# A change to a kernel

A Trainium2 kernel in Tile for eight cores. Each change is traced through the code before it is run; then its result is given, and at the end why.

## The inputs

From the reference program:

~~~python
kernel_name = 'mk_recurrent_d2_jaxref_r8_8caf19'
~~~

The reference program's inputs, by name, type and shape, before any split over the cores:

~~~text
L0_attn_x: bfloat16 [16, 256, 128]
L0_attn_W_w: bfloat16 [384, 128]
L0_attn_W_b: bfloat16 [384]
L0_attn_proj_w: bfloat16 [128, 128]
L0_attn_proj_b: bfloat16 [128]
L0_attn_ln_g: bfloat16 [128]
L0_attn_ln_b: bfloat16 [128]
L0_attn_rpb: bfloat16 [511, 16]
L0_ffn_gate_W: bfloat16 [128, 8]
L0_ffn_gate_b: bfloat16 [8]
L0_ffn_W1: bfloat16 [8, 128, 512]
L0_ffn_b1: bfloat16 [8, 512]
L0_ffn_W2: bfloat16 [8, 512, 128]
L0_ffn_b2: bfloat16 [8, 128]
L1_attn_W_Q: bfloat16 [128, 128]
L1_attn_W_K: bfloat16 [128, 128]
L1_attn_W_V: bfloat16 [128, 128]
L1_ffn_Wr: bfloat16 [128, 8]
L1_ffn_rb: bfloat16 [8]
L1_ffn_W1: bfloat16 [8, 128, 256]
L1_ffn_W2: bfloat16 [8, 256, 128]
L1_ffn_W3: bfloat16 [8, 128, 256]
L1_ffn_Ws1: bfloat16 [128, 256]
L1_ffn_Ws2: bfloat16 [256, 128]
L1_ffn_Ws3: bfloat16 [128, 256]
~~~

## The kernel

This version passes the check below. Parts that the changes do not touch are left out, as marked.

~~~python
import numpy as np
import ml_dtypes
from contextlib import ExitStack
import concourse.bass as bass
import concourse.tile as tile
from concourse import mybir
F32 = mybir.dt.float32
F16 = mybir.dt.float16
BF = mybir.dt.bfloat16
AF = mybir.ActivationFunctionType
ALU = mybir.AluOpType
AX = mybir.AxisListType
PERM = np.arange(256).reshape(128, 2).T.reshape(256)
def input_shard_spec():
    return {"L0_attn_x": (("core_a", "core_b", "hbm"), None, None)}
def _constants():
    p = np.arange(128)
    ident = np.eye(128, dtype=np.float32)
    flip = np.eye(128, dtype=np.float32)[::-1].copy()
    upper = (p[:, None] <= p[None, :]).astype(np.float32)
    cb1 = np.concatenate([ident, flip, upper], axis=1).astype(ml_dtypes.bfloat16)
    n = PERM.astype(np.float64)
# ... lines 23 to 26 left out
    power = np.arange(256, dtype=np.float64) / 512.0
    scale = scale_vec[None, :] ** power[:, None]
    inv_freq = 1.0 / 10000.0 ** (np.arange(64, dtype=np.float64) / 64)
    sinus = np.arange(256, dtype=np.float64)[:, None] * inv_freq[None, :]
    rep = lambda a: np.repeat(a, 2, axis=-1).T[:, PERM]
    tabs = [np.cos(sinus) * scale, np.sin(sinus) * scale, np.cos(sinus) / scale, np.sin(sinus) / scale]
    tabs = np.concatenate([rep(a) for a in tabs], axis=1).astype(np.float16)
    iota = (np.arange(1024) + 1.0).astype(np.float16).reshape(1, 1024)
    masks = np.stack([((p % 32) // 8 == m) for m in range(4)], axis=1)
    prior = np.broadcast_to(np.arange(8, 0, -1), (128, 8))
    eoff = np.broadcast_to(128 * np.arange(8), (128, 8))
    scol = p[:, None] + 1 + 128 * np.arange(8)[None, :]
    ecol = np.broadcast_to(np.arange(8), (128, 8))
    heads = p[:, None] // 8 == np.arange(16)[None, :]
    cf = np.concatenate([masks, prior, eoff, scol, ecol, heads], axis=1).astype(np.float32)
    blk = (np.arange(1024)[None, :] // 128 == np.arange(8)[:, None]).astype(ml_dtypes.bfloat16)
    return cb1, decay, tabs, iota, cf, blk
def kernel(tc, ins, outs):
# ... lines 45 to 49 left out
    with ExitStack() as st:
        st.enter_context(nc.allow_non_contiguous_dma(reason="small parameter loads"))
        st.enter_context(nc.allow_low_precision(reason="bf16 activations"))
        wp = st.enter_context(tc.tile_pool(name="weights", bufs=1))
        sp = st.enter_context(tc.tile_pool(name="work", bufs=2))
        dp = st.enter_context(tc.tile_pool(name="dram", bufs=1, space=bass.MemoryType.DRAM))
        pbig = st.enter_context(tc.tile_pool(name="pbig", bufs=1, space=bass.MemoryType.PSUM))
        pps = st.enter_context(tc.tile_pool(name="pps", bufs=1, space=bass.MemoryType.PSUM))
        turn = {}
        def rt(shape, dt, name, tag, bufs=2):
            k = turn[tag] = turn.get(tag, -1) + 1
            return sp.tile(shape, dt, name=name, tag=f"{tag}_{k % bufs}", bufs=1)
        def big():
            k = turn["big"] = turn.get("big", -1) + 1
            return pbig.tile([128, 1024], F32, name="big", tag=f"big{k % 2}", bufs=1)
        free_banks = [0, 1, 2, 3]
        def ps(dt=F32, hold=False, shape=None):
            k = free_banks.pop(0)
            t = pps.tile(shape or [128, 512 if dt == F32 else 1024], dt, name="ps", tag=f"ps{k}", bufs=1)
            if not hold:
                free_banks.append(k)
                return t
            return t, k
        def give(k):
            free_banks.append(k)
        V, S, G, T = nc.vector, nc.scalar, nc.gpsimd, nc.tensor
# ... lines 76 to 79 left out
        xs = [wp.tile([128, 2, 128], BF, name=f"xs{b}") for b in range(2)]
        cb = wp.tile([128, 384], BF, name="cb")
        ident, flip, upper = cb[:, 0:128], cb[:, 128:256], cb[:, 256:384]
        ww = wp.tile([128, 3, 128], BF, name="ww")
        rp = wp.tile([128, 2, 16], BF, name="rp")
        cf = wp.tile([128, 52], F32, name="cf")
        hm, prior, eoff, scol = cf[:, 0:4], cf[:, 4:12], cf[:, 12:20], cf[:, 20:28]
        wb3 = wp.tile([128, 3], BF, name="wb3")
        gw = wp.tile([128, 8], BF, name="gw")
        iot = wp.tile([128, 1024], F16, name="iot")
        pw = wp.tile([128, 128], BF, name="pw")
        rowp = wp.tile([128, 128], BF, name="rowp")
        blk = wp.tile([128, 1024], BF, name="blk")
        b1 = wp.tile([128, 512], BF, name="b1")
        w1 = wp.tile([128, 8, 512], BF, name="w1")
        w2 = wp.tile([128, 8, 4, 128], BF, name="w2")
        b2 = wp.tile([128, 1024], BF, name="b2")
        wq = wp.tile([128, 128], BF, name="wq")
        wk = wp.tile([128, 128], BF, name="wk")
        wv = wp.tile([128, 128], BF, name="wv")
        wr = wp.tile([128, 8], BF, name="wr")
        tabs = wp.tile([128, 1024], F16, name="tabs")
        dec = wp.tile([128, 512], BF, name="dec")
        m1 = wp.tile([128, 9, 256], BF, name="m1")
        m3 = wp.tile([128, 9, 256], BF, name="m3")
        m2 = wp.tile([128, 9, 2, 128], BF, name="m2")
        EB = wp.tile([128, 16, 256], BF, name="EB")
        erd = dp.tile([16, 384], BF, name="erd")
        rtd = dp.tile([256, 4096], BF, name="rtd")
        ER = wp.tile([16, 384], BF, name="ER")
# ... lines 110 to 112 left out
        def bcast_load(q, name, src, n):
            t = wp.tile([128, n], BF, name=name)
            q(out=t[:], in_=src.rearrange("(o d) -> o d", o=1).broadcast_to([128, n]))
            return t
        MS = tc.manual_schedule
        ET = mybir.EngineType
        with MS(engines={ET.SP}):
# ... lines 120 to 123 left out
            ld(out=cf[:], in_=cf_d[:])
            gb = bcast_load(ld, "gb", ins["L0_ffn_gate_b"], 8)
        sld(out=cb[:], in_=cb_d[:])
        sld(out=wb3[:], in_=ins["L0_attn_W_b"].rearrange("(s p) -> p s", p=128))
# ... lines 128 to 133 left out
        ones = wp.tile([128, 128], BF, name="ones")
        V.memset(ones[:], 1.0)
        fl = wp.tile([128, 69], BF, name="fl")
        nhalf = wp.tile([128, 4], F32, name="nhalf")
# ... lines 138 to 151 left out
        def normalise(dsts, srcs, mv, rs):
            for i, (dst, src) in enumerate(zip(dsts, srcs)):
                V.tensor_scalar(out=dst, in0=src, scalar1=mv[:, i, 0:1], scalar2=rs[:, i : i + 1], op0=ALU.subtract, op1=ALU.mult)
        two = lambda t: [t[:, i, :] for i in range(2)]
        def evac(eng, dst, src):
            if eng == "v":
                V.tensor_copy(out=dst, in_=src)
            else:
                S.copy(out=dst, in_=src)
        def trans(dst, srcs, eng="v", perm=None):
            p = ps(BF)
            n = len(srcs)
            for i, s in enumerate(srcs):
                T.transpose(p[:, i * 128 : (i + 1) * 128], s, ident if perm is None else perm)
            evac(eng, dst, p[:, 0 : n * 128])
        def trans_nat(dst, srcs, eng, perm=None):
            p = ps(BF)
            for i, s in enumerate(srcs):
                T.transpose(p[:, i * 128 : (i + 1) * 128], s, ident if perm is None else perm)
            evac(eng, dst.rearrange("d (p i) -> d i p", i=2), p[:, 0:256].rearrange("d (i p) -> d i p", i=2))
        bc3 = lambda t, n: t.rearrange("p (o e) -> p o e", o=1).broadcast_to([128, n, 8])
        bl3 = lambda t, n: t.rearrange("p (i o) -> p i o", o=1).broadcast_to([128, n, 8])
        def first_max(lv, n, dst, tag):
            mx = rt([128, n], F32, name="mx", tag=tag + "mx")
            V.reduce_max(out=mx[:], in_=lv, axis=AX.X)
            eq = rt([128, n, 8], F32, name="eq", tag=tag + "eq")
            V.tensor_tensor(out=eq[:], in0=lv, in1=bl3(mx[:], n), op=ALU.is_equal)
            V.tensor_mul(out=eq[:], in0=eq[:], in1=bc3(prior, n))
            pm = rt([128, n], F32, name="pm", tag=tag + "pm")
            V.reduce_max(out=pm[:], in_=eq[:], axis=AX.X)
            V.tensor_tensor(out=dst, in0=eq[:], in1=bl3(pm[:], n), op=ALU.is_equal)
        start_order = MS(engines={ET.DVE, ET.Activation, ET.Pool, ET.PE})
        start_order.__enter__()
        isq = float(1.0 / np.sqrt(128.0))
        G.memset(ER[:, 0:128], 0.0)
        G.memset(fl[:, 68:69], 1.0)
        vs = [wp.tile([128, 2, 16, 9], BF, name=f"vs{b}") for b in range(2)]
        xT = [wp.tile([128, 256], BF, name=f"xT{b}") for b in range(2)]
        xn = [wp.tile([128, 2, 128], BF, name=f"xn{b}") for b in range(2)]
        xnT = [wp.tile([128, 256], BF, name=f"xnT{b}") for b in range(2)]
        xnR = [wp.tile([128, 256], BF, name=f"xnR{b}") for b in range(2)]
        qT = [wp.tile([128, 256], BF, name=f"qT{b}") for b in range(2)]
        km = [[wp.tile([128, 256], BF, name=f"km{m}_{b}") for m in range(4)] for b in range(2)]
        h0 = wp.tile([128, 4, 1024], BF, name="h0")
        scr = wp.tile([128, 1], F32, name="scr")
        S.activation(out=scr[:], in_=ones[:, 0:1], func=AF.Exp)
        zer = wp.tile([128, 512], BF, name="zer")
        V.memset(zer[:], 0.0)
        warm, warm_k = ps(hold=True)
        def fill(n):
            for _ in range(n):
                T.matmul(warm[:], lhsT=ones[:], rhs=zer[:], start=True, stop=True)
        def scores0(b, t):
            s_ps = big()
            if t < 4:
                jj, mm = t // 2, t % 2
                for b2 in range(2):
                    for a in range(2):
                        r = slice(32 * (2 * jj + a), 32 * (2 * jj + a) + 32)
                        o = a * 512 + b2 * 256
                        T.matmul(s_ps[:, o : o + 256], lhsT=km[b][2 * mm + b2][r, 128:256], rhs=qT[b][r, :], start=True, stop=True)
                eb = EBv[:, jj, :, mm]
                pat = dict(a=2, b=2)
            else:
                jj = t - 4
                for m in range(4):
                    for a in range(2):
                        r = slice(32 * (2 * jj + a), 32 * (2 * jj + a) + 32)
                        o = a * 512 + m * 128
                        T.matmul(s_ps[:, o : o + 128], lhsT=km[b][m][r, 0:128], rhs=qT[b][r, 128:256], start=True, stop=True)
                eb = EB[:, 8 * jj : 8 * jj + 8, 0:128].rearrange("p (a b) q -> p a b q", a=2)
                pat = dict(a=2, b=4)
            e = rt([128, 1024], BF, name="e", tag="e", bufs=12)
            S.activation(out=e[:], in_=s_ps[:], func=AF.Exp, scale=isq)
            ev = e[:].rearrange("p (a b q) -> p a b q", **pat)
            E0[b][t] = e
            EBT[b][t] = (ev, eb)
        POOL_T = ((0, 1), (0,))
        EBT = [{}, {}]
        E0 = [{}, {}]
        def mask0(b, t):
            ev, eb = EBT[b][t]
            (G if t in POOL_T[b] else V).tensor_mul(out=ev, in0=ev, in1=eb)
        def keys_queries(b, eng):
            p = ps()
            T.matmul(p[:, 0:256], lhsT=wT[:, 0:128], rhs=xnT[b][:], start=True, stop=True)
            T.matmul(p[:, 256:512], lhsT=wT[:, 128:256], rhs=xnR[b][:], start=True, stop=True)
            if eng == "s":
                S.activation(out=qT[b][:], in_=p[:, 0:256], func=AF.Identity, bias=wbf[:, 0:1])
            else:
                V.tensor_scalar_add(out=qT[b][:], in0=p[:, 0:256], scalar1=wbf[:, 0:1])
            kT = rt([128, 256], BF, name="kT", tag="kT")
            V.tensor_scalar_add(out=kT[:], in0=p[:, 256:512], scalar1=wbf[:, 1:2])
            for m in range(4):
                V.tensor_scalar_mul(out=km[b][m][:], in0=kT[:], scalar1=hm[:, m : m + 1])
        def values(b, eng):
            p = ps()
            for i in range(2):
                T.matmul(p[:, i * 128 : (i + 1) * 128], lhsT=xnR[b][:, i * 128 : (i + 1) * 128], rhs=wT[:, 256:384], start=True, stop=True)
            evac(eng, vs[b][:, :, :, 0:8], p[:, 0:256].rearrange("p (i h d) -> p i h d", i=2, h=16))
        fill(8)
        mv0, rs0 = [], []
        for b in range(2):
            mv, rs = stats(two(xs[b]), "s0")
            mv0.append(mv)
            rs0.append(rs)
        for b in range(2):
            G.memset(vs[b][:, :, :, 8:9], 1.0)
        for c in range(4):
            gld(out=b1[32 * c : 32 * c + 8, :], in_=ins["L0_ffn_b1"])
            gld(out=blk[32 * c : 32 * c + 8, :], in_=blk_d[:])
        wbf = wp.tile([128, 3], F32, name="wbf")
        normalise(two(xn[0]), two(xs[0]), mv0[0], rs0[0])
        V.tensor_copy(out=wbf[:], in_=wb3[:])
        wT = wp.tile([128, 384], BF, name="wT")
        trans(xT[0][:], two(xs[0]), "v")
        trans(wT[:], [ww[:, i, :] for i in range(3)], "s")
        trans_nat(xnT[0][:], two(xn[0]), "s")
        trans_nat(xnR[0][:], two(xn[0])[::-1], "s", flip)
        trans(xT[1][:], two(xs[1]), "v")
        normalise(two(xn[1]), two(xs[1]), mv0[1], rs0[1])
        gps = ps()
        T.matmul(gps[:, 0:8], lhsT=ones[:], rhs=gw[:], start=True, stop=True)
        gc = wp.tile([128, 8], F32, name="gc")
        gh = wp.tile([128, 2, 8], BF, name="gh")
        keys_queries(0, "s")
        rps, rps_k = ps(hold=True)
        T.matmul(rps[0:16, 128:256], lhsT=rp[:, 0, :], rhs=flip, start=True, stop=True)
        T.matmul(rps[0:16, 0:128], lhsT=rp[:, 1, :], rhs=flip, start=True, stop=True)
        fill(4)
        V.scalar_tensor_tensor(out=gc[:], in0=gps[:, 0:8], scalar=-1.0 / 128, in1=gw[:], op0=ALU.mult, op1=ALU.add)
        V.tensor_copy(out=gh[:, 0, :], in_=gc[:])
        V.tensor_sub(out=gh[:, 1, :], in0=gc[:], in1=gh[:, 0, :])
        lps, lps_k = ps(hold=True)
        for i in range(4):
            for k in range(2):
                T.matmul(lps[:, i * 8 : i * 8 + 8], lhsT=xT[i // 2][:, (i % 2) * 128 : (i % 2) * 128 + 128], rhs=gh[:, k, :], start=(k == 0), stop=(k == 1))
        rmx = wp.tile([16, 2], F32, name="rmx")
        V.reduce_max(out=rmx[:, 0:1], in_=rps[0:16, 0:256], axis=AX.X)
        ch = wp.tile([16, 1], F32, name="ch")
        lg = wp.tile([128, 4, 8], F32, name="lg")
        gl = lambda i: V.scalar_tensor_tensor(out=lg[:, i, :], in0=lps[:, i * 8 : i * 8 + 8], scalar=rs0[i // 2][:, i % 2 : i % 2 + 1], in1=gb[:], op0=ALU.mult, op1=ALU.add)
        gl(0)
        V.tensor_scalar(out=ch[:], in0=rmx[:, 0:1], scalar1=rps[0:16, 0:1], scalar2=-0.5, op0=ALU.add, op1=ALU.mult)
        for i in range(1, 4):
            gl(i)
        give(lps_k)
        scores0(0, 0)
        S.activation(out=ER[:, 128:384], in_=rps[0:16, 0:256], func=AF.Exp, bias=ch[:], scale=1.0)
        scores0(0, 1)
        fill(2)
        ecol = cf[:, 28:36]
        m8 = wp.tile([128, 4, 8], F32, name="m8r")
        i8 = wp.tile([128, 4, 8], mybir.dt.uint16, name="i8r")
        for i in range(4):
            V.max(out=m8[:, i, :], in_=lg[:, i, :])
        for i in range(4):
            V.max_index(out=i8[:, i, :], in_max=m8[:, i, :], in_values=lg[:, i, :])
        mk = wp.tile([128, 4, 8], BF, name="mk")
        V.tensor_tensor(out=mk[:], in0=bc3(ecol, 4), in1=i8[:, :, 0:1].broadcast_to([128, 4, 8]), op=ALU.is_equal)
        pe2 = wp.tile([128, 2, 4, 8], F32, name="pe2")
        V.tensor_mul(out=pe2[:, 1], in0=mk[:], in1=bc3(eoff, 4))
        cps = ps()
        for i in range(4):
            for i2 in range(i + 1):
                T.matmul(cps[:, i * 8 : i * 8 + 8], lhsT=(upper if i2 == i else ones[:]), rhs=mk[:, i2, :], start=(i2 == 0), stop=(i2 == i))
        V.tensor_reduce(out=rmx[:, 1:2], in_=rps[0:16, 0:256], axis=AX.X, op=ALU.min)
        give(rps_k)
        rg = wp.tile([16, 2], F32, name="rg")
        V.tensor_scalar_add(out=rg[:], in0=rmx[:], scalar1=ch[:])
        rg2 = wp.tile([16, 2], F32, name="rg2")
        V.tensor_scalar(out=rg2[:], in0=rg[:], scalar1=-80.0, scalar2=30.0, op0=ALU.max, op1=ALU.min)
        V.tensor_tensor(out=rg2[:], in0=rg2[:], in1=rg[:], op=ALU.is_equal)
        V.tensor_mul(out=fl[0:16, 68:69], in0=rg2[:, 0:1], in1=rg2[:, 1:2])
        scores0(0, 2)
        V.tensor_mul(out=pe2[:, 0], in0=cps[:, 0:32].rearrange("p (i e) -> p i e", i=4), in1=mk[:])
        po = wp.tile([128, 2, 4], F32, name="po")
        V.reduce_sum(out=po[:], in_=pe2[:], axis=AX.X)
        slot = wp.tile([128, 4], F32, name="slot")
        V.tensor_add(out=slot[:], in0=po[:, 0, :], in1=po[:, 1, :])
        fill(1)
        give(warm_k)
        trans_nat(xnT[1][:], two(xn[1]), "s")
        trans_nat(xnR[1][:], two(xn[1])[::-1], "s", flip)
        Pd = []
        for i in range(4):
            t = wp.tile([128, 1024], BF, name=f"Pd{i}")
            V.tensor_scalar(out=t[:], in0=iot[:], scalar1=slot[:, i : i + 1], scalar2=None, op0=ALU.is_equal)
            Pd.append(t)
        with MS(engines={ET.SP}):
            ld(out=erd[:], in_=ER[:])
            base = erd[:, 1:257]
            for hh in range(2):
                src = bass.AP(tensor=base.tensor, offset=base.offset + hh * 8 * 384, ap=[[1, 128], [384, 8], [1, 256]])
                ld(out=EB[:, hh * 8 : hh * 8 + 8, :], in_=src)
            for e in range(0, 8, 4):
                ld(out=w2[:, e : e + 4], in_=ins["L0_ffn_W2"][e : e + 4].rearrange("e (p c) d -> p e c d", c=4))
            ld(out=b2[:], in_=ins["L0_ffn_b2"].rearrange("e d -> (e d)").rearrange("(o f) -> o f", o=1).broadcast_to([128, 1024]))
            ld(out=rowp[:], in_=ins["L0_attn_proj_b"].rearrange("(o d) -> o d", o=1).broadcast_to([128, 128]))
            lng = bcast_load(ld, "lng", ins["L0_attn_ln_g"], 128)
            lnb = bcast_load(ld, "lnb", ins["L0_attn_ln_b"], 128)
            ld(out=wq[:], in_=ins["L1_attn_W_Q"])
            ld(out=wk[:], in_=ins["L1_attn_W_K"])
            ld(out=wv[:], in_=ins["L1_attn_W_V"])
            ld(out=wr[:], in_=ins["L1_ffn_Wr"])
            rb = bcast_load(ld, "rb", ins["L1_ffn_rb"], 8)
            ld(out=tabs[:], in_=tabs_d[:])
            ld(out=dec[:], in_=decay_d[:])
            ld(out=m3[:, 0:8, :], in_=ins["L1_ffn_W3"].rearrange("e d h -> d e h"))
            ld(out=m1[:, 0:8, :], in_=ins["L1_ffn_W1"].rearrange("e d h -> d e h"))
            ld(out=m2[:, 0:8], in_=ins["L1_ffn_W2"].rearrange("e (p c) d -> p e c d", c=2))
            ld(out=m3[:, 8, :], in_=ins["L1_ffn_Ws3"])
            ld(out=m1[:, 8, :], in_=ins["L1_ffn_Ws1"])
            ld(out=m2[:, 8], in_=ins["L1_ffn_Ws2"].rearrange("(p c) d -> p c d", c=2))
        xps_k = [ps(hold=True) for _ in range(2)]
        xps = [t for t, _ in xps_k]
        for i in range(4):
            for hf in range(2):
                T.matmul(xps[hf][:], lhsT=xn[i // 2][:, i % 2, :], rhs=Pd[i][:, hf * 512 : hf * 512 + 512], start=(i == 0), stop=(i == 3))
            if i == 1:
                scores0(0, 3)
                scores0(0, 4)
        xe = [wp.tile([128, 512], BF, name=f"xe{hf}") for hf in range(2)]
        evac("v", xe[0][:], xps[0][:])
        evac("v", xe[1][:], xps[1][:])
        for _, k in xps_k:
            give(k)
        scores0(0, 5)
        values(0, "v")
        pob = wp.tile([128, 2, 4], BF, name="pob")
        V.tensor_copy(out=pob[:], in_=po[:])
        V.tensor_scalar(out=fl[:, 64:68], in0=po[:, 0, :], scalar1=128.5, scalar2=None, op0=ALU.is_lt)
        w1v = w1[:].rearrange("p e (q c) -> p e c q", c=4)
        def experts_in(hf, c2):
            hs = slice(hf * 512, hf * 512 + 512)
            hp = big()
            for cc in range(2):
                c = 2 * c2 + cc
                r = slice(32 * c, 32 * c + 8)
                T.matmul(hp[:, cc * 512 : cc * 512 + 512], lhsT=b1[r, :].rearrange("e (q c) -> e c q", c=4)[:, c, :], rhs=blk[r, hs], start=True, stop=True, skip_group_check=True)
            for cc in range(2):
                for e4 in range(4):
                    e = hf * 4 + e4
                    o = cc * 512 + e4 * 128
                    T.matmul(hp[:, o : o + 128], lhsT=w1v[:, e, 2 * c2 + cc, :], rhs=xe[hf][:, e4 * 128 : e4 * 128 + 128], start=False, stop=True, skip_group_check=True)
            S.activation(out=h0[:, 2 * c2 : 2 * c2 + 2, hs], in_=hp[:].rearrange("p (c s) -> p c s", c=2), func=AF.Gelu)
        projT = wp.tile([128, 128], BF, name="projT")
        lng2 = wp.tile([128, 128], BF, name="lng2")
        lnb2 = wp.tile([128, 128], BF, name="lnb2")
        brow = wp.tile([128, 128], BF, name="brow")
        def proj_consts():
            trans(projT[:], [pw[:]], "v")
            yield
            G.tensor_scalar_mul(out=lng2[:], in0=lng[:], scalar1=0.5)
            G.tensor_scalar_mul(out=lnb2[:], in0=lnb[:], scalar1=0.5)
            bps = ps()
            T.matmul(bps[:, 0:128], lhsT=wb3[:, 2:3].broadcast_to([128, 128]), rhs=projT[:], start=True, stop=True)
            V.tensor_add(out=brow[:], in0=bps[:, 0:128], in1=rowp[:])
            yield
        bc = lambda t: t[:].rearrange("p (o d) -> p o d", o=1).broadcast_to([128, 2, 128])
        def project0(xn_, on, gates, dst):
            y, y_k = ps(hold=True)
# ... lines 414 to 428 left out
            for i in range(2):
                V.scalar_tensor_tensor(out=yc[:, i, :], in0=yv[:, i, :], scalar=mv[:, i, 0:1], in1=ga[:, i, :], op0=ALU.subtract, op1=ALU.mult)
            give(y_k)
            yield
            for i in range(2):
                V.scalar_tensor_tensor(out=dst[:, i, :], in0=yc[:, i, :], scalar=rs[:, i : i + 1], in1=gx[:, i, :], op0=ALU.mult, op1=ALU.add)
            yield
        def attention0(b, on):
            o_ps, o_k = ps(hold=True, shape=[128, 2, 2, 8, 9])
            rc = rt([128, 2, 2, 8], F32, name="rc", tag="rc")
            def near(h):
                j, m = h // 4, h % 4
                e0 = E0[b][(j // 2) * 2 + m // 2]
                o0 = (j % 2) * 512 + (m % 2) * 256
                T.matmul(o_ps[:, h // 8, 0, h % 8, :], lhsT=e0[:, o0 : o0 + 128], rhs=vs[b][:, 1, h, :], start=False, stop=True, skip_group_check=True)
                T.matmul(o_ps[:, h // 8, 1, h % 8, :], lhsT=e0[:, o0 + 128 : o0 + 256], rhs=vs[b][:, 1, h, :], start=False, stop=True, skip_group_check=True)
# ... lines 445 to 462 left out
            for jj in range(2):
                cl = rt([128, 2, 8], F32, name="cl", tag="cl")
                V.tensor_scalar(out=cl[:], in0=o_ps[:, jj, :, :, 8], scalar1=1e-17, scalar2=1e35, op0=ALU.max, op1=ALU.min)
                V.tensor_tensor(out=fl[:, 32 * b + 16 * jj : 32 * b + 16 * jj + 16].rearrange("p (i h) -> p i h", i=2), in0=cl[:], in1=o_ps[:, jj, :, :, 8], op=ALU.is_equal)
            give(o_k)
            yield
        def gate(fo_ap, xs_):
            th = rt([128, 256], BF, name="th", tag="th")
            S.activation(out=th[:], in_=fo_ap, func=AF.Tanh, scale=0.5)
            g2 = rt([128, 2, 128], BF, name="g2", tag="g2")
            V.scalar_tensor_tensor(out=g2[:].rearrange("p i d -> p (i d)"), in0=th[:], scalar=1.0, in1=fo_ap, op0=ALU.add, op1=ALU.mult)
            ga = rt([128, 2, 128], BF, name="ga", tag="ga")
            G.tensor_mul(out=ga[:], in0=g2[:], in1=bc(lng2))
            G.tensor_mul(out=g2[:], in0=g2[:], in1=bc(lnb2))
            gx = rt([128, 2, 128], F32, name="gx", tag="gx")
            G.tensor_add(out=gx[:], in0=g2[:], in1=xs_)
            return ga, gx
        x1 = [wp.tile([128, 2, 128], F32, name=f"x1_{b}") for b in range(2)]
        PT = wp.tile([128, 8, 512], BF, name="PT")
        ye = [wp.tile([128, 512], BF, name=f"ye{hf}") for hf in range(2)]
        sl16 = wp.tile([128, 512], F16, name="sl16")
        def places():
            slb = ps()
            for i in range(4):
                for k in range(2):
                    T.matmul(slb[:, i * 128 : i * 128 + 128], lhsT=pob[:, k, i : i + 1].broadcast_to([128, 128]), rhs=ident, start=(k == 0), stop=(k == 1))
            evac("v", sl16[:], slb[:])
            yield
            for e in range(8):
                V.tensor_scalar(out=PT[:, e, :], in0=sl16[:], scalar1=scol[:, e : e + 1], scalar2=None, op0=ALU.is_equal)
                if e % 4 == 3:
                    yield
        def experts_mid(hf):
            yp, y_k = ps(hold=True)
            for e4 in range(4):
                e = hf * 4 + e4
                for c in range(4):
                    T.matmul(yp[:, e4 * 128 : e4 * 128 + 128], lhsT=h0[:, c, e * 128 : e * 128 + 128], rhs=w2[:, e, c, :], start=(c == 0), stop=(c == 3))
                if e4 == 1:
                    yield
            V.tensor_add(out=ye[hf][:], in0=yp[:], in1=b2[:, hf * 512 : hf * 512 + 512])
            give(y_k)
            yield
        def experts_out(b, fo):
            for i in range(2 * b, 2 * b + 2):
                for e in range(8):
                    T.matmul(fo[:, i * 128 : i * 128 + 128], lhsT=PT[:, e, i * 128 : i * 128 + 128], rhs=ye[e // 4][:, (e % 4) * 128 : (e % 4) * 128 + 128], start=(e == 0), stop=(e == 7))
        wrot = wp.tile([128, 2, 128], BF, name="wrot")
        def rotated():
            for i, w in enumerate((wq, wk)):
                src = w[:].rearrange("p (h two) -> p h two", two=2)
                dst = wrot[:, i, :].rearrange("p (h two) -> p h two", two=2)
                G.tensor_scalar_mul(out=dst[:, :, 0], in0=src[:, :, 1], scalar1=-1.0)
                G.tensor_copy(out=dst[:, :, 1], in_=src[:, :, 0])
        m1v = m1[:].rearrange("p e (q c) -> p e c q", c=2)
        m3v = m3[:].rearrange("p e (q c) -> p e c q", c=2)
        n1 = [wp.tile([128, 2, 128], BF, name=f"n1_{b}") for b in range(2)]
        nT = [wp.tile([128, 256], BF, name=f"nT{b}") for b in range(2)]
        wg = [wp.tile([128, 2, 8], F32, name=f"wg{b}") for b in range(2)]
        s1 = [wp.tile([128, 2, 128], BF, name=f"s1_{b}") for b in range(2)]
        xw = [wp.tile([128, 8, 256], BF, name=f"xw{b}") for b in range(2)]
        def norm1(b):
            x1t = two(x1[b])
            mv, rs = stats(x1t, "s1")
            yield
            normalise(two(n1[b]), x1t, mv, rs)
            trans(nT[b][:], two(n1[b]), "s")
            yield
        def route1(b):
            lp = ps()
            for i in range(2):
                T.matmul(lp[:, i * 8 : i * 8 + 8], lhsT=nT[b][:, i * 128 : i * 128 + 128], rhs=wr[:], start=True, stop=True)
            wide = lambda n, dt=F32: rt([128, 2, 8], dt, name=n, tag=n)
            l, lr, m8, ma, df, th = wide("l"), wide("lr"), wide("m8"), wide("ma"), wide("df"), wide("thr")
            i8 = wide("i8", mybir.dt.uint16)
            lv = lp[:, 0:16].rearrange("p (i e) -> p i e", i=2)
            V.scalar_tensor_tensor(out=lr[:], in0=lv, scalar=isq, in1=bc3(rb[:], 2), op0=ALU.mult, op1=ALU.add)
            V.tensor_scalar_mul(out=l[:], in0=lv, scalar1=isq)
            yield
            for i in range(2):
                V.max(out=m8[:, i, :], in_=lr[:, i, :])
            for i in range(2):
                V.max_index(out=i8[:, i, :], in_max=m8[:, i, :], in_values=lr[:, i, :])
            yield
            e2 = rt([128, 2, 2, 8], F32, name="e2", tag="e2")
            V.tensor_tensor(
                out=e2[:], in0=ecol.rearrange("p (a k e) -> p a k e", a=1, k=1).broadcast_to([128, 2, 2, 8]),
                in1=i8[:, :, 0:2].rearrange("p i (k o) -> p i k o", o=1).broadcast_to([128, 2, 2, 8]), op=ALU.is_equal,
            )
            yield
            V.tensor_add(out=ma[:], in0=e2[:, :, 0, :], in1=e2[:, :, 1, :])
            yield
            V.tensor_mul(out=df[:], in0=ma[:], in1=l[:])
            yield
            dl = rt([128, 2], F32, name="dl", tag="dl")
            V.reduce_sum(out=dl[:], in_=df[:], axis=AX.X)
            yield
            V.scalar_tensor_tensor(out=df[:], in0=bl3(dl[:], 2), scalar=-0.5, in1=l[:], op0=ALU.mult, op1=ALU.add)
            S.activation(out=th[:], in_=df[:], func=AF.Tanh)
            V.tensor_scalar_mul(out=ma[:], in0=ma[:], scalar1=0.5)
            yield
            V.scalar_tensor_tensor(out=wg[b][:], in0=th[:], scalar=1.0, in1=ma[:], op0=ALU.add, op1=ALU.mult)
            yield
        def scaled(w_ap, tokens, dst, eng):
            dg = rt([128, 8, 128], BF, name="dg", tag="dg")
            G.affine_select(
                out=dg[:], in_=w_ap.rearrange("p (e o) -> p e o", o=1).broadcast_to([128, 8, 128]),
                compare_op=ALU.is_equal, fill=0.0, base=0, pattern=[[0, 8], [-1, 128]], channel_multiplier=1,
            )
            for hf in range(2):
                p = ps()
                T.matmul(p[:], lhsT=tokens, rhs=dg[:, hf * 4 : hf * 4 + 4, :], start=True, stop=True)
                evac("v" if hf == eng else "s", dst[:, hf * 4 : hf * 4 + 4, :], p[:].rearrange("p (e t) -> p e t", e=4))
        def weigh1(b):
            t = rt([128, 8, 128], BF, name="dg", tag="dg")
            for e in range(8):
                V.tensor_scalar_mul(out=t[:, e, :], in0=n1[b][:, 0, :], scalar1=wg[b][:, 0, e : e + 1])
            p = ps(BF)
            for e in range(8):
                T.transpose(p[:, e * 128 : e * 128 + 128], t[:, e, :], ident)
            S.copy(out=xw[b][:, :, 0:128], in_=p[:].rearrange("p (e t) -> p e t", e=8))
            yield
            scaled(wg[b][:, 1, :], n1[b][:, 1, :], xw[b][:, :, 128:256], 2)
            yield
        qk1 = [[wp.tile([128, 256], BF, name=f"qk{i}_{b}") for i in range(2)] for b in range(2)]
        def rope1(b):
            for i, (w, tab) in enumerate(((wq, qtab), (wk, ktab))):
                p = ps()
                T.matmul(p[:, 0:256], lhsT=w[:], rhs=nT[b][:], start=True, stop=True)
                T.matmul(p[:, 256:512], lhsT=wrot[:, i, :], rhs=nT[b][:], start=True, stop=True)
                t = rt([128, 512], BF, name="qkt", tag="qkt")
                V.tensor_mul(out=t[:], in0=p[:], in1=tab)
                yield
                G.tensor_add(out=qk1[b][i][:], in0=t[:, 0:256], in1=t[:, 256:512])
                yield
        def mix1(b):
            q, k = qk1[b]
            s_ps, s_k = ps(hold=True)
            for i in range(2):
                T.matmul(s_ps[:, i * 256 : i * 256 + 256], lhsT=q[:, i * 128 : i * 128 + 128], rhs=k[:], start=True, stop=True)
            yield
            mx = rt([128, 2], F32, name="mx1", tag="mx1")
            V.reduce_max(out=mx[:], in_=s_ps[:].rearrange("p (i k) -> p i k", i=2), axis=AX.X, negate=True)
            yield
            pe = rt([128, 2, 256], BF, name="pe", tag="pe")
            sm = rt([128, 2], F32, name="sm", tag="sm")
            for i in range(2):
                S.activation(out=pe[:, i, :], in_=s_ps[:, i * 256 : i * 256 + 256], func=AF.Exp, bias=mx[:, i : i + 1], scale=1.0, accum_out=sm[:, i : i + 1])
            give(s_k)
            vp = ps()
            for i in range(2):
                T.matmul(vp[:, i * 128 : i * 128 + 128], lhsT=nT[b][:, i * 128 : i * 128 + 128], rhs=wv[:], start=True, stop=True)
            v = rt([128, 2, 128], BF, name="v", tag="v")
            S.copy(out=v[:].rearrange("p i d -> p (i d)"), in_=vp[:, 0:256])
            G.tensor_mul(out=pe[:], in0=pe[:], in1=decay)
            yield
            rc = rt([128, 2], F32, name="rc1", tag="rc1")
            V.reciprocal(out=rc[:], in_=sm[:])
            pT = rt([128, 2, 256], BF, name="pT", tag="pT")
            trans(pT[:].rearrange("p a q -> p (a q)"), [pe[:, i, k * 128 : k * 128 + 128] for k in range(2) for i in range(2)], "v")
            yield
            op = ps()
            for i in range(2):
                for k2 in range(2):
                    T.matmul(op[:, i * 128 : i * 128 + 128], lhsT=pT[:, k2, i * 128 : i * 128 + 128], rhs=v[:, k2, :], start=(k2 == 0), stop=(k2 == 1))
            for i in range(2):
                S.activation(out=s1[b][:, i, :], in_=op[:, i * 128 : i * 128 + 128], func=AF.Copy, scale=rc[:, i : i + 1])
            yield
        def run(*gens):
            gens = list(gens)
            while gens:
                for g in list(gens):
                    if next(g, g) is g:
                        gens.remove(g)
        def chain(*gens):
            for g in gens:
                yield from g
        def first1(b):
            run(norm1(b))
            run(route1(b), rope1(b))
        flag = wp.tile([1, 1], mybir.dt.int32, name="flag")
        def check():
            fps = ps()
            T.matmul(fps[0:1, 0:69], lhsT=ones[:, 0:1], rhs=fl[:], start=True, stop=True)
            fsum = wp.tile([1, 1], F32, name="fsum")
            V.reduce_sum(out=fsum[:], in_=fps[0:1, 0:69], axis=AX.X)
            V.tensor_scalar(out=flag[:], in0=fsum[:], scalar1=8831.5, scalar2=None, op0=ALU.is_lt)
        def wait(n):
            for _ in range(n):
                yield
        on0 = [wp.tile([128, 2, 128], BF, name=f"on0_{b}") for b in range(2)]
        fo_t = []
        pl = places()
        at = [attention0(b, on0[b][:]) for b in range(2)]
        gts = [[None, None] for b in range(2)]
        pj = [project0(xn[b], on0[b], gts[b], x1[b]) for b in range(2)]
        md = [experts_mid(hf) for hf in range(2)]
        def do_gate(b):
            ga, gx = gate(fo_t[0][:, b * 256 : b * 256 + 256], xs[b][:])
            gts[b][0], gts[b][1] = ga, gx
        mask0(0, 0)
        mask0(0, 1)
        experts_in(0, 0)
        keys_queries(1, "v")
        experts_in(0, 1)
        values(1, "v")
        next(pl)
        pc = proj_consts()
        next(pc)
        mask0(0, 4)
        mask0(0, 2)
        experts_in(1, 0)
        next(pc)
        mask0(0, 3)
        mask0(0, 5)
        rotated()
        experts_in(1, 1)
        scores0(1, 0)
        mask0(1, 0)
        next(pl)
        next(md[0])
        next(md[0])
        next(pl)
        for _ in range(6):
            next(at[0])
        scores0(1, 1)
        next(md[1])
        next(md[1])
        scores0(1, 4)
        next(at[0])
        next(at[0])
        mask0(1, 1)
        scores0(1, 5)
        fo_h = ps(hold=True)
        fo_t.append(fo_h[0])
        experts_out(0, fo_t[0])
        next(pj[0])
        next(at[0])
        scores0(1, 2)
        next(pj[0])
        mask0(1, 4)
        experts_out(1, fo_t[0])
        do_gate(0)
        scores0(1, 3)
        mask0(1, 5)
        for _ in range(4):
            next(at[1])
        mask0(1, 2)
        next(at[1])
        do_gate(1)
        give(fo_h[1])
        mask0(1, 3)
        next(at[1])
        next(pj[0])
        nm = norm1(0)
        next(pj[0])
        next(at[1])
        next(at[1])
        next(nm)
        next(at[1])
        check()
        run(pj[1], chain(nm, route1(0)), chain(wait(3), rope1(0)))
        fv = nc.values_load(flag[0:1, 0:1], min_val=0, max_val=1)
        def fallback():
            un = lambda shape, dt, name: rt(shape, dt, name=name, tag=name, bufs=1)
            xsu, xnu, mku = un([128, 512], BF, "xsu"), un([128, 512], BF, "xnu"), un([128, 32], BF, "mku")
            xnTu, xnRu, x1u = un([128, 512], BF, "xnTu"), un([128, 512], BF, "xnRu"), un([128, 512], F32, "x1u")
            for b in range(2):
                sl = slice(b * 256, b * 256 + 256)
                G.tensor_copy(out=xsu[:, sl], in_=xs[b][:].rearrange("p i d -> p (i d)"))
                G.tensor_copy(out=xnu[:, sl], in_=xn[b][:].rearrange("p i d -> p (i d)"))
                G.tensor_copy(out=xnTu[:, sl], in_=xnT[b][:])
                G.tensor_copy(out=xnRu[:, sl], in_=xnR[b][:])
            G.tensor_copy(out=mku[:], in_=mk[:].rearrange("p i e -> p (i e)"))
            mka = un([128, 2, 256], F32, "mka")
            rbase = ins["L0_attn_rpb"]
            for k in range(2):
                G.memset(mka[:, k, :], 0.0)
                G.affine_select(out=mka[:, k, :], in_=mka[:, k, :], compare_op=ALU.is_ge, fill=-3e38, base=255 - 128 * k, pattern=[[-1, 256]], channel_multiplier=-1)
                nc.sync.dma_start(
                    out=rtd[k * 128 : k * 128 + 128, :].rearrange("p (k h) -> p k h", h=16),
                    in_=bass.AP(tensor=rbase.tensor, offset=rbase.offset + k * 128 * 16, ap=[[16, 128], [16, 256], [1, 16]]),
                )
            with tc.For_i(0, 2) as bi:
                xsc, xnc, xTc, xRc = [un([128, 256], BF, n) for n in ("xsc", "xnc", "xTc", "xRc")]
# ... lines 748 to 763 left out
                with tc.For_i(0, 2) as bq:
# ... lines 765 to 769 left out
                    with tc.For_i(0, 4) as j:
# ... lines 771 to 782 left out
                        lo = un([128, 4, 256], F32, "lo")
                        V.scalar_tensor_tensor(out=lo[:], in0=s_ps[:].rearrange("p (m k) -> p m k", m=4), scalar=isq, in1=pr[:], op0=ALU.mult, op1=ALU.add)
                        V.tensor_add(out=lo[:], in0=lo[:], in1=mkq[:].rearrange("p (o k) -> p o k", o=1).broadcast_to([128, 4, 256]))
                        mx = un([128, 4], F32, "smx")
                        wide = lambda t: t[:].rearrange("p (m o) -> p m o", o=1).broadcast_to([128, 4, 256])
                        V.reduce_max(out=mx[:], in_=lo[:], axis=AX.X)
                        V.tensor_sub(out=lo[:], in0=lo[:], in1=wide(mx))
                        V.tensor_scalar_max(out=lo[:], in0=lo[:], scalar1=-1e4)
                        S.activation(out=lo[:], in_=lo[:], func=AF.Exp)
                        sm = un([128, 4], F32, "ssm")
                        V.reduce_sum(out=sm[:], in_=lo[:], axis=AX.X)
                        V.reciprocal(out=sm[:], in_=sm[:])
                        V.tensor_mul(out=pr[:], in0=lo[:], in1=wide(sm))
# ... lines 796 to 813 left out
                with tc.For_i(0, 4) as c:
# ... lines 815 to 822 left out
                    hc = un([128, 256], BF, "hc")
                    S.activation(out=hc[:], in_=hp[:, 0:256], func=AF.Gelu)
                    V.tensor_copy(out=h[:, bass.ds(c * 256, 256)], in_=hc[:])
                fo = un([128, 256], F32, "fos")
                with tc.For_i(0, 2) as i:
# ... lines 828 to 839 left out
                    fi = un([128, 128], F32, "fi")
                    V.reduce_sum(out=fi[:], in_=pr[:].rearrange("p e d -> p d e"), axis=AX.X)
                    V.tensor_copy(out=fo[:, bass.ds(i * 128, 128)], in_=fi[:])
                gates = gate(fo[:], xsc[:].rearrange("p (i d) -> p i d", i=2))
                x1c = un([128, 2, 128], F32, "x1c")
                run(project0(xnc[:].rearrange("p (i d) -> p i d", i=2), on, gates, x1c))
                V.tensor_copy(out=x1u[:, bass.ds(bi * 256, 256)], in_=x1c[:].rearrange("p i d -> p (i d)"))
            for b in range(2):
# ... lines 848 to 852 left out
        def ffn1(b):
            acc, acc_k = ps(hold=True)
            sls = {}
            def gate_part(g0_, ng):
                vb = big()
                for e in range(g0_, g0_ + ng):
                    for c in range(2):
                        o = (e - g0_) * 512 + c * 256
                        T.matmul(vb[:, o : o + 256], lhsT=m3v[:, e, c, :], rhs=nT[b][:], start=True, stop=True)
                sl = rt([128, 1024], BF, name="e", tag="e", bufs=12)
                S.activation(out=sl[:, 0 : ng * 512], in_=vb[:, 0 : ng * 512], func=AF.Silu)
                for e in range(g0_, g0_ + ng):
                    sls[e] = sl[:, (e - g0_) * 512 : (e - g0_) * 512 + 512]
            def up_part(e):
                ub = ps()
                for c in range(2):
                    T.matmul(ub[:, c * 256 : c * 256 + 256], lhsT=m1v[:, e, c, :], rhs=(xw[b][:, e, :] if e < 8 else nT[b][:]), start=True, stop=True)
                hh = rt([128, 2, 256], BF, name="hh", tag="hh", bufs=3)
                V.tensor_mul(out=hh[:].rearrange("p c t -> p (c t)"), in0=ub[:], in1=sls[e])
                return hh
            def down_part(e, hh):
                for i in range(2):
                    for c in range(2):
                        T.matmul(acc[:, i * 128 : i * 128 + 128], lhsT=hh[:, c, i * 128 : i * 128 + 128], rhs=m2[:, e, c, :], start=(e == 8 and c == 0 and i == 0), stop=(e == 7 and c == 1), skip_group_check=True)
# ... lines 877 to 880 left out
            for e in (8, 0, 1, 2, 3, 4, 5, 6, 7):
                hh = up_part(e)
                if e in (0, 2, 4):
                    gate_part(e + 2, 2)
                if prev is not None:
                    down_part(*prev)
                prev = (e, hh)
                yield
            down_part(*prev)
            gg = rt([128, 2, 128], BF, name="gg", tag="gg")
            S.activation(out=gg[:].rearrange("p i d -> p (i d)"), in_=acc[:, 0:256], func=AF.Silu)
            give(acc_k)
            yield
            V.tensor_mul(out=s1[b][:], in0=s1[b][:], in1=gg[:])
            V.tensor_add(out=mine[b][:].rearrange("p (i d) -> p i d", i=2), in0=s1[b][:], in1=x1[b][:])
            cc.remote_dma_broadcast_einops(every[b][:], mine[b][:], remote_sem=cc.sems[b], repeat="R p f -> S p R f")
            yield
        mine = [wp.tile([128, 256], BF, name=f"mine{b}") for b in range(2)]
        every = [wp.tile([128, 8, 256], BF, name=f"every{b}") for b in range(2)]
        with tc.collective(replica_groups=[list(range(8))], shared_outs=[every[0][:], every[1][:]], sems=2) as cc:
            with MS(engines={ET.DVE, ET.Activation, ET.Pool, ET.PE}):
                f0, f1 = ffn1(0), ffn1(1)
                next(f0)
                nm = norm1(1)
                next(nm)
                w0, x0 = weigh1(0), mix1(0)
                next(w0)
                next(f0)
                next(x0)
                next(w0)
                next(nm)
                run(f0, chain(route1(1), weigh1(1)), rope1(1), x0)
                run(f1, mix1(1))
            ov = out.rearrange("(r b) (p i) d -> b p r (i d)", b=2, i=2)
            for b in range(2):
                cc.wait_inc(cc.sems[b], 16, acquire=[every[b][:]])
                for g in range(2):
                    (nc.sync if g else nc.scalar).dma_start(out=ov[b][:, 4 * g : 4 * g + 4, :], in_=every[b][:, 4 * g : 4 * g + 4, :])
~~~

## The check

Each version is built for the chip and then run in the instruction-level simulator with its race detector on. The run must end, and the outputs must be finite and agree with the reference within bounds. A version can fail by a data race, a semaphore race, a deadlock, NaN or inf, wrong values, a read of memory that it has not written, or a refusal by the build. The simulator fills memory that was never written with NaN and refuses most reads of bytes that still belong to an earlier tile. Tile gives a tile its slot at its first write; tiles of one tag take their slots in the order in which the code first writes them, while other ready work may be reordered; a deadlock over slots is found when the kernel is built.

## Change 1, to the kernel above

~~~diff
--- before.py
+++ after.py
@@ -282,24 +282,22 @@
         V.scalar_tensor_tensor(out=gc[:], in0=gps[:, 0:8], scalar=-1.0 / 128, in1=gw[:], op0=ALU.mult, op1=ALU.add)
         V.tensor_copy(out=gh[:, 0, :], in_=gc[:])
         V.tensor_sub(out=gh[:, 1, :], in0=gc[:], in1=gh[:, 0, :])
+        rmx = wp.tile([16, 2], F32, name="rmx")
+        V.reduce_max(out=rmx[:, 0:1], in_=rps[0:16, 0:256], axis=AX.X)
+        ch = wp.tile([16, 1], F32, name="ch")
+        V.tensor_scalar(out=ch[:], in0=rmx[:, 0:1], scalar1=rps[0:16, 0:1], scalar2=-0.5, op0=ALU.add, op1=ALU.mult)
+        scores0(0, 0)
+        S.activation(out=ER[:, 128:384], in_=rps[0:16, 0:256], func=AF.Exp, bias=ch[:], scale=1.0)
+        scores0(0, 1)
         lps, lps_k = ps(hold=True)
         for i in range(4):
             for k in range(2):
                 T.matmul(lps[:, i * 8 : i * 8 + 8], lhsT=xT[i // 2][:, (i % 2) * 128 : (i % 2) * 128 + 128], rhs=gh[:, k, :], start=(k == 0), stop=(k == 1))
-        rmx = wp.tile([16, 2], F32, name="rmx")
-        V.reduce_max(out=rmx[:, 0:1], in_=rps[0:16, 0:256], axis=AX.X)
-        ch = wp.tile([16, 1], F32, name="ch")
+        fill(2)
         lg = wp.tile([128, 4, 8], F32, name="lg")
-        gl = lambda i: V.scalar_tensor_tensor(out=lg[:, i, :], in0=lps[:, i * 8 : i * 8 + 8], scalar=rs0[i // 2][:, i % 2 : i % 2 + 1], in1=gb[:], op0=ALU.mult, op1=ALU.add)
-        gl(0)
-        V.tensor_scalar(out=ch[:], in0=rmx[:, 0:1], scalar1=rps[0:16, 0:1], scalar2=-0.5, op0=ALU.add, op1=ALU.mult)
-        for i in range(1, 4):
-            gl(i)
+        for i in range(4):
+            V.scalar_tensor_tensor(out=lg[:, i, :], in0=lps[:, i * 8 : i * 8 + 8], scalar=rs0[i // 2][:, i % 2 : i % 2 + 1], in1=gb[:], op0=ALU.mult, op1=ALU.add)
         give(lps_k)
-        scores0(0, 0)
-        S.activation(out=ER[:, 128:384], in_=rps[0:16, 0:256], func=AF.Exp, bias=ch[:], scale=1.0)
-        scores0(0, 1)
-        fill(2)
         ecol = cf[:, 28:36]
         m8 = wp.tile([128, 4, 8], F32, name="m8r")
         i8 = wp.tile([128, 4, 8], mybir.dt.uint16, name="i8r")
@@ -315,20 +313,13 @@
         for i in range(4):
             for i2 in range(i + 1):
                 T.matmul(cps[:, i * 8 : i * 8 + 8], lhsT=(upper if i2 == i else ones[:]), rhs=mk[:, i2, :], start=(i2 == 0), stop=(i2 == i))
-        V.tensor_reduce(out=rmx[:, 1:2], in_=rps[0:16, 0:256], axis=AX.X, op=ALU.min)
-        give(rps_k)
-        rg = wp.tile([16, 2], F32, name="rg")
-        V.tensor_scalar_add(out=rg[:], in0=rmx[:], scalar1=ch[:])
-        rg2 = wp.tile([16, 2], F32, name="rg2")
-        V.tensor_scalar(out=rg2[:], in0=rg[:], scalar1=-80.0, scalar2=30.0, op0=ALU.max, op1=ALU.min)
-        V.tensor_tensor(out=rg2[:], in0=rg2[:], in1=rg[:], op=ALU.is_equal)
-        V.tensor_mul(out=fl[0:16, 68:69], in0=rg2[:, 0:1], in1=rg2[:, 1:2])
         scores0(0, 2)
         V.tensor_mul(out=pe2[:, 0], in0=cps[:, 0:32].rearrange("p (i e) -> p i e", i=4), in1=mk[:])
         po = wp.tile([128, 2, 4], F32, name="po")
         V.reduce_sum(out=po[:], in_=pe2[:], axis=AX.X)
         slot = wp.tile([128, 4], F32, name="slot")
         V.tensor_add(out=slot[:], in0=po[:, 0, :], in1=po[:, 1, :])
+        scores0(0, 3)
         fill(1)
         give(warm_k)
         trans_nat(xnT[1][:], two(xn[1]), "s")
@@ -363,13 +354,20 @@
             ld(out=m3[:, 8, :], in_=ins["L1_ffn_Ws3"])
             ld(out=m1[:, 8, :], in_=ins["L1_ffn_Ws1"])
             ld(out=m2[:, 8], in_=ins["L1_ffn_Ws2"].rearrange("(p c) d -> p c d", c=2))
+        V.tensor_reduce(out=rmx[:, 1:2], in_=rps[0:16, 0:256], axis=AX.X, op=ALU.min)
+        give(rps_k)
+        rg = wp.tile([16, 2], F32, name="rg")
+        V.tensor_scalar_add(out=rg[:], in0=rmx[:], scalar1=ch[:])
+        rg2 = wp.tile([16, 2], F32, name="rg2")
+        V.tensor_scalar(out=rg2[:], in0=rg[:], scalar1=-80.0, scalar2=30.0, op0=ALU.max, op1=ALU.min)
+        V.tensor_tensor(out=rg2[:], in0=rg2[:], in1=rg[:], op=ALU.is_equal)
+        V.tensor_mul(out=fl[0:16, 68:69], in0=rg2[:, 0:1], in1=rg2[:, 1:2])
         xps_k = [ps(hold=True) for _ in range(2)]
         xps = [t for t, _ in xps_k]
         for i in range(4):
             for hf in range(2):
                 T.matmul(xps[hf][:], lhsT=xn[i // 2][:, i % 2, :], rhs=Pd[i][:, hf * 512 : hf * 512 + 512], start=(i == 0), stop=(i == 3))
             if i == 1:
-                scores0(0, 3)
                 scores0(0, 4)
         xe = [wp.tile([128, 512], BF, name=f"xe{hf}") for hf in range(2)]
         evac("v", xe[0][:], xps[0][:])
@@ -639,7 +637,8 @@
                 yield from g
         def first1(b):
             run(norm1(b))
-            run(route1(b), rope1(b))
+            run(route1(b))
+            S.activation(out=scr[:], in_=ones[:, 0:1], func=AF.Silu)
         flag = wp.tile([1, 1], mybir.dt.int32, name="flag")
         def check():
             fps = ps()
@@ -687,8 +686,8 @@
             next(at[0])
         scores0(1, 1)
         next(md[1])
+        scores0(1, 4)
         next(md[1])
-        scores0(1, 4)
         next(at[0])
         next(at[0])
         mask0(1, 1)
@@ -696,14 +695,14 @@
         fo_h = ps(hold=True)
         fo_t.append(fo_h[0])
         experts_out(0, fo_t[0])
+        scores0(1, 2)
         next(pj[0])
         next(at[0])
-        scores0(1, 2)
+        mask0(1, 4)
         next(pj[0])
-        mask0(1, 4)
+        scores0(1, 3)
         experts_out(1, fo_t[0])
         do_gate(0)
-        scores0(1, 3)
         mask0(1, 5)
         for _ in range(4):
             next(at[1])
@@ -713,15 +712,18 @@
         give(fo_h[1])
         mask0(1, 3)
         next(at[1])
-        next(pj[0])
-        nm = norm1(0)
+        S.activation(out=scr[:], in_=ones[:, 0:1], func=AF.Silu)
         next(pj[0])
         next(at[1])
         next(at[1])
+        next(pj[1])
+        next(pj[0])
+        nm = norm1(0)
+        next(at[1])
         next(nm)
-        next(at[1])
+        next(pj[1])
         check()
-        run(pj[1], chain(nm, route1(0)), chain(wait(3), rope1(0)))
+        run(chain(nm, route1(0)), pj[1])
         fv = nc.values_load(flag[0:1, 0:1], min_val=0, max_val=1)
         def fallback():
             un = lambda shape, dt, name: rt(shape, dt, name=name, tag=name, bufs=1)
@@ -903,14 +905,15 @@
                 next(f0)
                 nm = norm1(1)
                 next(nm)
-                w0, x0 = weigh1(0), mix1(0)
+                w0, x0, x1_ = weigh1(0), mix1(0), mix1(1)
                 next(w0)
                 next(f0)
-                next(x0)
+                r0, r1 = rope1(0), rope1(1)
                 next(w0)
                 next(nm)
-                run(f0, chain(route1(1), weigh1(1)), rope1(1), x0)
-                run(f1, mix1(1))
+                next(r0)
+                run(f0, chain(route1(1), weigh1(1)), chain(r0, r1, wait(1), x0, x1_))
+                run(f1)
             ov = out.rearrange("(r b) (p i) d -> b p r (i d)", b=2, i=2)
             for b in range(2):
                 cc.wait_inc(cc.sems[b], 16, acquire=[every[b][:]])
~~~

### Trace

1. The hunks in order.
 - Start region: the `rmx`/`ch` lines, `scores0(0,0)`, the `ER` exp and `scores0(0,1)` move ahead of `lps`. `gl` becomes a loop.
 - Range check (`reduce min`, `give(rps_k)`, `rg`, `rg2`, `fl[0:16,68:69]`): moves to just before `xps`. `scores0(0,3)` moves before `give(warm_k)`. Touches PSUM tags ps0..ps3, big0/1 and tag e.
 - `first1`: loses `rope1(b)` and gains a Silu into `scr`.
 - Middle: `scores0(1,4)`, `(1,2)`, `(1,3)` and `mask0(1,4)` move. A Silu into `scr` is added, and `pj[1]` starts earlier.
 - The run before `values_load` loses `rope1(0)`.
 - Tail: `x1_ = mix1(1)`, `r0`, `r1`; `next(x0)` becomes `next(r0)`. The last chain is `chain(r0, r1, wait(1), x0, x1_)` and `run(f1)` stands alone.

2. PSUM banks of the start region. `warm` holds 0, leaving [1,2,3]. The pops xT0 1, wT 2, xnT0 3, xnR0 1, xT1 2, gps 3 leave [1,2,3]. `keys_queries(0)` takes 1, leaving [2,3,1]. `rps` holds 2 and `lps` holds 3, leaving [1]. After `give(lps_k)` the list is [1,3]; `cps` takes 1, leaving [3,1]. With `rps` still held, `give(warm_k)` gives [3,1,0]. `trans_nat` takes 3, then 1, leaving [0,3,1]. `give(rps_k)` gives [0,3,1,2]; `xps` holds 0 and 3. No pop meets an empty list, and bank 2 stays reserved until the min reduction has read it.

3. Could `ch` or `rmx` be read too soon? `V.reduce_max(out=rmx[:, 0:1]...)` precedes `ch`, and `ch` precedes the `ER` activation. `rmx[:, 1:2]` is written directly before `rg` reads `rmx[:]`. `fl[0:16,68:69]` is written long before `check()`. The semaphores between engines come from Tile. Closed by these lines.

4. Do the `scores0` moves disturb the e or big rotation? The calls still run (0,0)…(0,5), then (1,0),(1,1),(1,4),(1,5),(1,2),(1,3), the order of the earlier text, so all twelve e slots fall as before. `scores0` reads `km` and `qT`, both written in `keys_queries`; `EB` is read only by `mask0`. `mask0(1,4)` follows `scores0(1,4)`. Closed.

5. Generator counts in the middle region. `at[1]` is advanced 4, 1, 1, 1, 1, 1, nine in all, as before. `pj[0]` is advanced four times, the fourth before `next(nm)`, so `x1[0]` is written before `stats` reads it. Its `y` bank is given in the third, before `pj[1]` takes one. `pj[1]` starts after eight advances of `at[1]`, the point at which `pj[0]` starts against `at[0]`. Its held bank joins the `o_ps` bank, leaving two free. Part of `project0` is left out, so its scratch tags cannot be traced. The added Silu lines read `ones`, memset at the start, and write `scr`, which nothing reads. No fault shows.

6. Is `qk1[0]` still produced, with `rope1(0)` gone from before `values_load`? `r0 = rope1(0)` runs in the tail, and `mix1(0)` sits after `r0` in the chain. `rope1(1)` reads `nT[1]`, written by the second `next(nm)` before the run. Closed for `qk1`.

7. The other consumer of `mix1(0)` is `ffn1(0)`: `V.tensor_mul(out=s1[b][:], in0=s1[b][:], in1=gg[:])`. Does `s1[0]` get written first? The only printed writer of `s1[b]` other than this line is the fifth segment of `mix1`: `S.activation(out=s1[b][:, i, :], ..., func=AF.Copy, scale=rc[...])`. So the rounds of the last `run` must be counted.

8. Count of `f0`. Four lines of `ffn1` are left out. `prev` and the gate parts for expert 8 and experts 0, 1 must be set up there, as the printed `gate_part(e + 2, 2)` covers only 2 to 7. A yield there is implied by the passing order: expert 0 reads all of `xw[0][:, 0, :]`, whose second half is written by the second `next(w0)`, after the second `next(f0)`. So the second `next(f0)` reaches at most the yield of expert 8. With one hidden yield, run rounds 1 to 8 are experts 0 to 7. Round 9 is the last `down_part` and `gg`, and round 10 is the `tensor_mul` on `s1[0]`, `mine[0]` and the broadcast.

9. Count of the chain. `rope1` yields four times: multiply, add, multiply, add. One has gone to `next(r0)`.
 - Rounds 1 to 3: the rest of `r0`.
 - Rounds 4 to 7: `r1`.
 - Round 8: the single yield of `wait(1)`.
 - Round 9: `x0` score matmuls.
 - Round 10: `reduce_max`.
 - Round 11: exp and values.
 - Round 12: reciprocal and transposes.
 - Round 13: `s1[0]` is written.

 In `run`, `f0` is first in each round. So the read of `s1[0]` is emitted in round 10, three rounds before the write. One more hidden yield would put it in round 11, still early.

10. How did the earlier text order these? It advanced `x0` once before the run and listed it directly, so its fifth segment fell in round 4, well ahead of round 10. The change removes that margin.

11. What does round 10 read? `s1` comes from `wp.tile(...)` with its own name and `bufs=1`, and no printed line writes it before. Tile derives dependencies from the order in which instructions are traced, so it makes the later `S.activation` wait for the `tensor_mul`, not the other way round. The multiply is itself the tile's first writer and takes its own unwritten bytes as `in0`. No schedule can repair this.

12. For `b = 1`, `x1_` finishes inside the same run, which ends before `run(f1)`, so `s1[1]` is written first. Banks in the tail: `acc` of `f0` and `s_ps` are held, two at most, leaving others free. No second fault.

13. Weighing: the start and middle moves close on their lines. The tail has a fault certain on every schedule: `ffn1(0)` reads `s1[0]` before `mix1(0)` has written it. The simulator would meet that as a read of never-written memory. A NaN in the output is the other face of the same fault, but the read itself comes first. The forecast is a failure by an unwritten read.

Verdict before the run: it reads memory that it has not written, or goes out of bounds (chance of passing: 4 in 100).

### Result

The version read memory that it had not written, or went out of bounds.

~~~text
concourse.bass_interp.WorkerFailure: Worker process crashed during simulation: 1 (exit code 1), 2 (exit code 1), 3 (exit code 1), 4 (exit code 1), 5 (exit code 1), 6 (exit code 1), 7 (exit code 1), 8 (exit code 1)
Worker 1 raised RuntimeError: Attempt to read data for sbuf tensor s1_0_473 (id: 117) accessed memory that's uninitialized
(The other workers' errors are in this exception's `raised`, and on stderr.)
~~~

## Trying a fix

Steps 7 and 9 found this: `s1_0_473` in the message is `s1[0]`, read by the `tensor_mul` in `ffn1(0)` before the last segment of `mix1(0)` writes it. The chain order put `r1` and `wait(1)` ahead of `x0`. A repair must finish `x0` before that read.

~~~diff
--- before.py
+++ after.py
@@ -913,5 +913,5 @@
                 next(nm)
                 next(r0)
-                run(f0, chain(route1(1), weigh1(1)), chain(r0, r1, wait(1), x0, x1_))
+                run(f0, chain(route1(1), weigh1(1)), chain(r0, x0, r1, wait(1), x1_))
                 run(f1)
             ov = out.rearrange("(r b) (p i) d -> b p r (i d)", b=2, i=2)
~~~

The rest of `r0` takes rounds 1 to 3 and `x0` rounds 4 to 8, so `s1[0]` is written before the read in round 10. More hidden yields in `ffn1` only delay that read. `acc` and `s_ps` hold two banks, leaving two, and `x1_` still ends before `run(f1)`. The remaining risk is a second fault in the left-out lines of `project0` or `attention0`; it weighs little. Chance of passing: 90 in 100.

The patched version passed the check.

The run confirms that with `x0` directly after `r0` the multiply in `ffn1(0)` meets written bytes; the patched version was not run on a chip. The patch cures the fault by moving the producer. It gives up the place of `r1` ahead of `x0` and the `wait(1)` between `r0` and `x0`; `x1_` keeps both. `s1[1]` needs no mending, since `x1_` ends before `run(f1)`. How many yields stand in the left-out lines of `ffn1` cannot be read from the text, so round 10 is the earliest round of the multiply that the passing order allows.

## Why change 1 failed

The deciding rule is how Tile tracks accesses: it takes dependencies from the order in which the code issues instructions, so a read issued before the tile's only producer is a read of unwritten bytes. Before the change, the early `next(x0)` and the place of `x0` directly in `run` kept the write ahead of the read. A chip would multiply leftover bytes into `mine[0]` and broadcast them, which the code shows is harm.

The trace in hindsight. The forecast was right, and steps 7 to 9 decided it. Recounted, the four `rope1` yields, the single `wait(1)` yield, the five `mix1` segments, the earlier text's round 4 and the bank list of step 2 all hold.

Step 8 inferred a yield in left-out lines. The pass bears out that there is at least one: without it the second `next(f0)` would reach expert 0 and read the half of `xw[0]` that the second `next(w0)` writes only later. It does not settle whether there are more, and each further yield would put the multiply one round later, still after the patched write in round 8. Step 5 rested in part on the left-out lines of `project0` and `attention0`. The patched version keeps that region of the change as it was, so its passing settles the doubt for the simulator. The trace named no second fault, and the run showed none.

To carry over. When generators are advanced in turn and a producer is moved into a longer chain, count the rounds to the producer's write and to the consumer's read, and within an equal round check which generator is listed first.
